# A change to a kernel

A Trainium2 kernel in raw Bass. Each change is traced through the code before it is run; then its result is given, and at the end why.

## The inputs

From the reference program:

~~~python
kernel_name = 'mk_decoder_preln_d1_seqx_r8_5eba38'
~~~

The reference program's inputs, by name, type and shape:

~~~text
x: float32 [2, 256, 512]
ctx_4096: float32 [2, 512, 512]
L0_attn_norm_w: float32 [512]
L0_attn_in_proj_w: float32 [18560, 512]
L0_attn_conv_w: float32 [10240, 4]
L0_attn_conv_b: float32 [10240]
L0_attn_dt_bias: float32 [128]
L0_attn_A_log: float32 [128]
L0_attn_Dp: float32 [128]
L0_attn_gnorm_w: float32 [8192]
L0_attn_out_proj_w: float32 [512, 8192]
L0_xattn_x1_scale: float32 [1]
L0_xattn_x1_zp: float32 [1]
L0_xattn_x2_scale: float32 [1]
L0_xattn_x2_zp: float32 [1]
L0_ffn_W: float32 [512, 512]
L0_ffn_b: float32 [512]
L0_ffn_A: float32 [512, 32]
L0_ffn_Bmat: float32 [32, 512]
L0_ffn_LiMEs: float32 [8, 32]
~~~

## The kernel

This version passes the check below. Parts that the changes do not touch are left out, as marked.

~~~python
import concourse.bass as bass
from concourse import mybir
from contextlib import ExitStack
D = 512
B, S = 2, 256
T = B * S
P = 128
TT = T // P
KT = D // P
HEADS, HD, GROUPS = 128, 64, 8
INNER = HEADS * HD
PAIRS = INNER // P
PPG = PAIRS // GROUPS
TAPS = 4
W_IN = 2 * KT * P
W_ALL = W_IN + D
# ... lines 17 to 19 left out
BC_ROW = BC_W + 2 * (TAPS + 1)
CTX = 512
EXPERTS, RANK = 8, 32
GATE = RANK + EXPERTS
# ... lines 24 to 28 left out
WARM_UP = 40
def late(count):
    return not isinstance(count, int) or count > 0
def build(nc, x_d, ctx_d, wdt_d, dtpar_d, normw_d, wmain_d, wbc_d, quant_d, wffn_d, ffnb_d,
# ... lines 33 to 36 left out
    with ExitStack() as ctx:
        def sb(name, shape, dt=f32):
            return ctx.enter_context(nc.sbuf_tensor(name, shape, dt))
        def sem(name):
            return ctx.enter_context(nc.semaphore(name))
        cs_dram = nc.dram_tensor("cs_rows", [HEADS, T], f32).ap()
        acc = sb("acc", [P, TT, D])
# ... lines 44 to 51 left out
        wout_lo = sb("wout_lo", [P, 4, D], f32r)
        bc_raw = sb("bc_raw", [P, BC_ROW])
# ... lines 54 to 59 left out
        conv = sb("conv", [P, T])
        conv_bc = sb("conv_bc", [P, T])
        hidT = sb("hidT", [P, 2, T])
        gate = sb("gate", [P, 2, T])
        bcT = sb("bcT", [P, 2, T])
# ... lines 65 to 72 left out
        rstd = sb("rstd", [P, TT])
        ident = sb("ident", [P, P])
# ... lines 75 to 82 left out
        mv = sb("mv", [P, TT, 2])
        qpar = sb("qpar", [P, 4])
        qinv = sb("qinv", [P, 2])
        qcon = sb("qcon", [P, 4])
        rowsum = sb("rowsum", [P, TT])
# ... lines 88 to 96 left out
        biasb = sb("biasb", [P, D])
        odd = sb("odd", [P, 1])
        limes = sb("limes", [EXPERTS, RANK])
        limesT = sb("limesT", [RANK, EXPERTS])
        ffn_small = sb("ffn_small", [P, 9, TT, EXPERTS])
# ... lines 102 to 105 left out
        residual = (yg[:, 0, :], yg[:, 1, :], sq[:, 0, :], sq[:, 1, :])
        wdt_hi, wdt_lo = y_hi[:, 0, :], y_lo[:, 0, :]
        dtT, csT = csb[:, 1, 0, :], csb[:, 1, 1, :]
        tmpA, tmpB, tmpC, onesT = csb[:, 2, 0, :], csb[:, 2, 1, :], csb[:, 3, 0, :], csb[:, 3, 1, :]
        qscaled = csb[:].rearrange("p r h t -> p (r h t)")[:, 0:TT * D].rearrange("p (t d) -> p t d", t=TT)
        ctxsum = csb[:].rearrange("p r h t -> p (r h t)")[:, TT * D:(TT + B) * D].rearrange("p (b d) -> p b d", b=B)
        qT = hidT[:].rearrange("p r t -> p (r t)").bitcast(bf16).rearrange("p (t d) -> p t d", t=TT)
        qround = gate[:].rearrange("p r t -> p (r t)").bitcast(bf16).rearrange("p (t d) -> p t d", t=TT)
        identb = sb("identb", [P, P], bf16)
        xT_hi, xT_lo = wout_hi, wout_lo
        zh = v[0:GATE, :]
        zp = conv[0:RANK, :]
        wT = conv_bc[0:EXPERTS, :]
        bmat = sqacc[0:RANK, :]
        zst = y_hi[0:3 * RANK, 0, :]
        bst = y_lo[0:3 * RANK, 0, :]
        def ctxq(n):
            return ctx_raw[:, n - 1, :].bitcast(bf16)[:, 0:D] if n else ctx_first[:]
        def wffn(k, lower):
            if k < 2:
                return (wbc_lo if lower else wbc_hi)[:, k * D:(k + 1) * D]
            return (wffn_lo if lower else wffn_hi)[:, (k - 2) * D:(k - 1) * D]
        ps_out = ctx.enter_context(nc.psum_tensor("ps_out", [P, TT, D], f32))
        ps_h = ctx.enter_context(nc.psum_tensor("ps_h", [P, T], f32))
        ps_z = ctx.enter_context(nc.psum_tensor("ps_z", [P, T], f32))
        ps_y = ctx.enter_context(nc.psum_tensor("ps_y", [P, T], f32))
# ... lines 132 to 138 stand in the diff
        pre_dve, pre_act, pre_pool, pre_pe = sem("pre_dve"), sem("pre_act"), sem("pre_pool"), sem("pre_pe")
        pe_hid, pe_gate, pe_bc, pe_cb = sem("pe_hid"), sem("pe_gate"), sem("pe_bc"), sem("pe_cb")
        pe_tr, pe_y, pe_out, pe_ss = sem("pe_tr"), sem("pe_y"), sem("pe_out"), sem("pe_ss")
        act_tap, act_hid, act_gate = sem("act_tap"), sem("act_hid"), sem("act_gate")
        act_tapbc, act_bc, act_exp = sem("act_tapbc"), sem("act_bc"), sem("act_exp")
        act_yhi, act_sq = sem("act_yhi"), sem("act_sq")
        dve_conv, dve_convbc, dve_hiddt = sem("dve_conv"), sem("dve_convbc"), sem("dve_hiddt")
        low_win, low_wout, low_wbc, dve_cb = sem("low_win"), sem("low_wout"), sem("low_wbc"), sem("dve_cb")
        dve_m, dve_v, dve_yg, dve_ylo = sem("dve_m"), sem("dve_v"), sem("dve_yg"), sem("dve_ylo")
        dve_ms, dve_acc, dve_sub = sem("dve_ms"), sem("dve_acc"), sem("dve_sub")
# ... lines 149 to 155 stand in the diff
        q_tr, q_copy, x_shift = sem("q_tr"), sem("q_copy"), sem("x_shift")
        x_mm, x_add, n_tr, n_hi, n_lo = sem("x_mm"), sem("x_add"), sem("n_tr"), sem("n_hi"), sem("n_lo")
        g_mm, g_copy, h_mm, bias_add = sem("g_mm"), sem("g_copy"), sem("h_mm"), sem("bias_add")
        mix_dve, mix_act, mix_pool, mix_pe = sem("mix_dve"), sem("mix_act"), sem("mix_pool"), sem("mix_pe")
        d_mm, y_done, h_turned = sem("d_mm"), sem("y_done"), sem("h_turned")
        def slots(eng, slot):
            for k in range(PPG):
                slot(eng, k, 0, k, True, False)
            with eng.Fori(1, GROUPS - 1) as g:
                for k in range(PPG):
                    slot(eng, PPG * g + k, g, k, False, False)
            for k in range(PPG):
                slot(eng, PPG * (GROUPS - 1) + k, GROUPS - 1, k, False, True)
        block = ctx.enter_context(nc.Block())
        @block.sync
        def _(eng):
# ... lines 172 to 183 stand in the diff
            eng.dma_start(limes[:], limes_d).then_inc(ffn_in, 16)
            eng.dma_start(limesT[:], limest_d).then_inc(ffn_in, 16)
            eng.wait_ge(pre_dve, DVE_CS)
            eng.dma_start(cs_dram, csT).then_inc(cs_out, 16)
            eng.wait_ge(cs_out, 16)
            def slot(eng, s, g, k, first, last):
                r = k % 4
                if not (first and k < 2):
                    if late(s - 3):
# ... lines 193 to 196 left out
                if late(s - 3):
                    eng.wait_ge(dve_sub, 8 * s - 24)
# ... lines 199 to 218 left out
        def _(eng):
# ... lines 220 to 227 left out
            eng.affine_select(out=causal[:, 0:P], in_=causal[:, 0:P], compare_op=ALU.is_ge, fill=0.0,
                              base=0, pattern=[[1, P]], channel_multiplier=-1).then_inc(pre_pool, 1)
            eng.affine_select(out=causal[:, S:S + P], in_=causal[:, S:S + P], compare_op=ALU.is_ge, fill=0.0,
                              base=0, pattern=[[1, P]], channel_multiplier=-1).then_inc(pre_pool, 1)
# ... lines 232 to 242 left out
            def lower_in(r4, r2, n):
                eng.wait_ge(pool_win, n)
                eng.tensor_tensor(win_lo[:, r2, :], w_raw[:, r4, 0:W_IN], win_hi[:, r2, :].bitcast(f32),
                                  ALU.subtract).then_inc(low_win, 1)
            def lower_out(r4, n):
                eng.wait_ge(pool_wout, n)
                eng.tensor_tensor(wout_lo[:, r4, :], w_raw[:, r4, W_IN:W_ALL], wout_hi[:, r4, :].bitcast(f32),
                                  ALU.subtract).then_inc(low_wout, 1)
            def lower_bc(n):
                eng.wait_ge(pool_wbc, n)
                eng.tensor_tensor(wbc_lo[:], bc_raw[:, 0:BC_W], wbc_hi[:].bitcast(f32),
                                  ALU.subtract).then_inc(low_wbc, 1)
            eng.wait_ge(bc_in, 16)
            eng.tensor_scalar(wbc_hi[:], bc_raw[:, 0:BC_W], 1.0, 0.0, ALU.mult, ALU.add).then_inc(pool_wbc, 1)
            eng.wait_ge(w_in[0], 16)
            split_in(0, 0)
            split_out(0)
            lower_bc(1)
# ... lines 261 to 267 stand in the diff
                eng.tensor_copy(cs_own[:, r2], cs_tok[:, :, ds(2 * s, 2)]).then_inc(pool_own, 1)
            own_sums(0, 0)
            def slot(eng, s, g, k, first, last):
                r2, r4 = k % 2, k % 4
                n4 = (k + 1) % 4
                if not (last and k == PPG - 1):
                    eng.wait_ge(w_in[n4], 16 * (2 * g + (k + 1) // 4 + 1))
                    if first and 0 < k < 3:
                        eng.wait_ge(pe_gate, s)
                    if late(s - 2):
                        eng.wait_ge(pe_out, s - 2)
                if k == 4:
                    eng.wait_ge(bc_in, 16 * (g + 2))
# ... lines 281 to 297 left out
            def sum_squares(s, g, k, first):
# ... lines 299 to 301 left out
                if k == 2:
                    if late(g):
                        eng.wait_ge(pe_ss, g)
                    eng.tensor_tensor(sqacc[:], sq[:, 0, :], sq[:, 1, :], ALU.add).then_inc(pool_sq, 1)
                else:
                    eng.wait_ge(pool_sq, (PPG - 1) * g + k - 2 if k else (PPG - 1) * (g - 1) + PPG - 2)
                    eng.tensor_tensor(sqacc[:], sqacc[:], sq[:, (k - 1) % 2, :], ALU.add).then_inc(pool_sq, 1)
            slots(eng, slot)
            eng.wait_ge(bc_in, 16 * (GROUPS + 2))
            eng.tensor_scalar(wffn_hi[:], bc_raw[:, 0:BC_W], 1.0, 0.0, ALU.mult, ALU.add).then_inc(pool_wbc, 1)
            eng.wait_ge(dve_ms, GROUPS)
            eng.tensor_tensor(rstd[:], ms[:], half_neg[:], ALU.pow).then_inc(pool_rstd, 1)
            eng.wait_ge(pool_wbc, GROUPS + 2)
            eng.tensor_tensor(wffn_lo[:], bc_raw[:, 0:BC_W], wffn_hi[:].bitcast(f32), ALU.subtract).then_inc(low_wbc, 1)
            def root(r, t):
# ... lines 317 to 331 stand in the diff
        @block.scalar
# ... lines 333 to 378 stand in the diff
                eng.activation(decay[:, r2].rearrange("p b h m -> p (b h m)"),
                               decay[:, r2].rearrange("p b h m -> p (b h m)"), ACT.Exp).then_inc(act_exp, 1)
                eng.wait_ge(dve_conv, 3 * s + 3)
                if late(s - 1):
                    eng.wait_ge(dve_v, s - 1)
                eng.activation(hidT[:, r2, :], conv[:], ACT.Silu).then_inc(act_hid, 1)
                eng.wait_ge(pe_gate, s + 1)
                if late(s - 1):
                    eng.wait_ge(dve_yg, s - 1)
                eng.activation(gate[:, r2, :], ps_z[:], ACT.Silu).then_inc(act_gate, 1)
                if not (first and k == 0):
                    finish_y(s, g, k, first)
            def finish_y(s, g, k, first):
                q2, q4 = (k - 1) % 2, (k - 1) % 4
                eng.wait_ge(dve_yg, s)
                if late(s - 2):
                    eng.wait_ge(pe_out, s - 2)
                eng.activation(y_hi[:, q2, :], yg[:, q2, :], ACT.Copy,
                               scale=w_raw[:, q4, W_ALL + 6:W_ALL + 7]).then_inc(act_yhi, 1)
                if not (first and k < 3):
                    gs, ks = (g, k - 3) if k >= 3 else (g - 1, k - 3 + PPG)
                    eng.wait_ge(pool_sq, (PPG - 1) * gs + max(ks, 1))
                eng.activation(sq[:, q2, :], yg[:, q2, :], ACT.Square).then_inc(act_sq, 1)
            slots(eng, slot)
# ... lines 403 to 408 stand in the diff
                eng.activation(qscaled[:, t, :], normed[:, t, :], ACT.Identity, bias=qpar[:, 1:2],
                               scale=qinv[:, 0:1]).then_inc(q_scaled, 1)
            def q_turned(t):
# ... lines 412 to 422 stand in the diff
            eng.activation(bst[0:RANK, :], bmat, ACT.Copy).then_inc(bst_done, 1)
            eng.activation(bst[2 * RANK:3 * RANK, :], bmat, ACT.Copy).then_inc(bst_done, 1)
# ... lines 425 to 442 stand in the diff
        @block.vector
        def _(eng):
            n_pre = [0]
            def pre(ins):
                n_pre[0] += 1
                ins.then_inc(pre_dve, 1)
            for t in range(TT):
                eng.wait_ge(x_in[t], 16)
                pre(eng.bn_stats(stats[:, t, :], acc[:, t, :]))
            for t in range(TT):
                eng.wait_ge(pre_dve, t + 1)
                pre(eng.bn_aggr(mv[:, t, :], stats[:, t, :]))
            eng.wait_ge(pre_dve, n_pre[0])
            pre(eng.tensor_scalar(lnv[:, 0, :], mv[:, :, 1], 1.0 + EPS_RMS, EPS * EPS_RMS, ALU.mult, ALU.add))
            pre(eng.tensor_scalar(ms[:], mv[:, :, 1], EPS, None, ALU.add))
            assert n_pre[0] == DVE_VAR
            eng.wait_ge(pre_act, 1)
            pre(eng.tensor_tensor(wdt_lo, wdt, wdt_hi.bitcast(f32), ALU.subtract))
            eng.wait_ge(pre_pool, 10)
            for t in range(TT):
                pre(eng.tensor_scalar(hnorm[:, t, :], acc[:, t, :], mv[:, t, 0:1], lnr[:, 0, t:t + 1],
                                      ALU.subtract, ALU.mult))
            assert n_pre[0] == DVE_H
            for k in range(KT):
                eng.wait_ge(pre_act, 2 + k)
# ... lines 468 to 480 stand in the diff
            eng.wait_ge(pre_dve, n_pre[0])
            pre(eng.scalar_tensor_tensor(out=tmpA, in0=tmpB, scalar=-1.0, in1=tmpA, op0=ALU.add, op1=ALU.subtract))
            def convolve(out, src, w, done, count):
                src_b = src.rearrange("p (b t) -> p b t", b=B)
                out_b = out.rearrange("p (b t) -> p b t", b=B)
                for n, back in enumerate((1, 2, 3)):
                    if n:
                        eng.wait_ge(done, count + n)
# ... lines 489 to 498 stand in the diff
            eng.wait_ge(pre_dve, n_pre[0])
            pre(eng.scalar_tensor_tensor(out=dtT, in0=dtT, scalar=0.0, in1=tmpC, op0=ALU.max, op1=ALU.add))
            eng.wait_ge(pre_dve, n_pre[0])
            eng.wait_ge(pre_act, 7)
            pre(eng.tensor_scalar(tmpA, dtT, negA[:], -1.0, ALU.mult, ALU.mult))
            eng.wait_ge(pre_dve, n_pre[0])
            for b in range(B):
# ... lines 506 to 517 stand in the diff
                    scale_hidden(s, k)
# ... lines 519 to 527 stand in the diff
                        eng.wait_ge(dve_m, s)
                    eng.wait_ge(pe_cb, 2 * g + 1)
                    eng.tensor_tensor(cbm[:, 1, :], (ps_y if first else ps_z)[:, 0:MJ], causal[:], ALU.mult).then_inc(dve_cb, 1)
                    eng.wait_ge(pe_cb, 2 * g + 2)
                    eng.tensor_tensor(cbm[:, 0, :], ps_t[:, 0:MJ], causal[:], ALU.mult).then_inc(dve_cb, 1)
                eng.wait_ge(act_tap, s + 1)
                convolve(conv[:], ps_h[:], w_raw[:, r4, W_ALL:W_ALL + TAPS], dve_conv, 3 * s)
                if k == 1 and not first:
                    mean_squares(g - 1)
                if first and k == 1:
                    eng.wait_ge(pre_pool, 11 + TT)
                if not (first and k == 0):
                    combine(s, k)
                eng.wait_ge(act_exp, s + 1)
                if k == 0:
                    eng.wait_ge(dve_cb, 2 * g + 2)
                eng.tensor_tensor(decay[:, r2], decay[:, r2], cbm[:].unsqueeze(2).broadcast_to([P, B, 2, MJ]),
# ... lines 545 to 556 stand in the diff
                                          ALU.add).then_inc(dve_half, 1)
                    eng.tensor_tensor(qcon[:, 2:3], qpar[:, 0:1], qpar[:, 2:3], ALU.mult).then_inc(dve_half, 1)
                    eng.wait_ge(dve_half, 5)
                    eng.tensor_scalar(qcon[:, 3:4], qcon[:, 0:1], qcon[:, 1:2], float(CTX), ALU.mult,
                                      ALU.mult).then_inc(dve_half, 1)
                    eng.wait_ge(ctx_in, 16)
                for n, (out, a, b, op0, op1) in enumerate((
                        (x, qinv[:, 1:2], qpar[:, 3:4], ALU.mult, ALU.add), (x, 0.0, 255.0, ALU.max, ALU.min),
                        (ctxq(k), ROUND, -(ROUND + CENTRE), ALU.add, ALU.add))):
                    if n:
                        eng.wait_ge(dve_ctx, 3 * k + n)
                    eng.tensor_scalar(out, x, a, b, op0, op1).then_inc(dve_ctx, 1)
# ... lines 569 to 610 left out
            def mean_squares(g):
                eng.wait_ge(pe_ss, g + 1)
                eng.tensor_scalar(ms[:], ps_t[:, 0:TT], 1.0 / (INNER // GROUPS), EPS_G, ALU.mult,
                                  ALU.add).then_inc(dve_ms, 1)
            def add_group(g):
                eng.wait_ge(pool_rstd, g + 1)
                eng.wait_ge(pe_out, PPG * (g + 1))
                for t in range(TT):
                    add_tile(t)
            def add_tile(t):
                eng.scalar_tensor_tensor(out=acc[:, t, :], in0=ps_out[:, t, :], scalar=rstd[:, t:t + 1],
                                         in1=acc[:, t, :], op0=ALU.mult, op1=ALU.add).then_inc(dve_acc, 1)
            slots(eng, slot)
            scale_hidden(PAIRS, 0)
            combine(PAIRS, 0)
            lower_y(PAIRS, 0)
            mean_squares(GROUPS - 1)
            eng.tensor_reduce(odd[:], ident[:].rearrange("p (n two) -> p n two", two=2)[:, :, 1], AX.X,
# ... lines 629 to 638 stand in the diff
                eng.bn_aggr(mv[:, t, :], stats[:, t, :]).then_inc(ln_step, 1)
                eng.wait_ge(ln_step, 2 * (TT * r + t) + 2)
                eng.tensor_scalar(lnv[:, r, t:t + 1], mv[:, t, 1:2], EPS, None, ALU.add).then_inc(ln_var, 1)
            def norm(r, t):
                eng.wait_ge(ln_root, TT * r + t + 1)
                if r:
                    eng.wait_ge(q_scaled, t + 1)
                eng.tensor_scalar(normed[:, t, :], acc[:, t, :], mv[:, t, 0:1], lnr[:, r, t:t + 1],
                                  ALU.subtract, ALU.mult).then_inc(ln_out, 1)
            def last_group(t):
                add_tile(t)
                eng.wait_ge(dve_acc, TT * (GROUPS - 1) + t + 1)
                variance(0, t)
            def quantise(t):
                eng.wait_ge(q_scaled, t + 1)
                eng.tensor_scalar(qscaled[:, t, :], qscaled[:, t, :], 0.0, 255.0, ALU.max, ALU.min).then_inc(q_step, 1)
                eng.wait_ge(q_step, t + 1)
# ... lines 656 to 669 stand in the diff
                eng.wait_ge(x_add, t + 1)
                variance(1, t)
            def n_lower(t):
                eng.wait_ge(n_hi, t + 1)
# ... lines 674 to 689 stand in the diff
            cross(1)
            norm(1, 0)
            quantise(3)
            norm(1, 1)
            cross(2)
            n_lower(0)
# ... lines 696 to 703 stand in the diff
            n_mix = [0]
            def mix(ins):
                n_mix[0] += 1
                ins.then_inc(mix_dve, 1)
            def settle():
                eng.wait_ge(mix_dve, n_mix[0])
# ... lines 710 to 718 stand in the diff
            settle()
            for n in range(2):
                mix(eng.tensor_reduce(ffn_one[:, 2, n:n + 1], (ab, wt)[n], AX.XY, ALU.max))
            settle()
            eng.wait_ge(dve_half, 7)
            mix(eng.tensor_scalar(ffn_one[:, 0, 0:2], ffn_one[:, 2, 0:2], odd[:], None, ALU.mult))
            assert n_mix[0] == MIX_ABS
            eng.wait_ge(mix_pool, 1)
            mix(eng.tensor_scalar(ffn_one[:, 3, 0:2], ffn_one[:, 1, 0:2], 1e-6, None, ALU.max))
# ... lines 728 to 777 left out
        def _(eng):
            mm = nc.tensor.matmul
            def tr(out, src, n=P):
                return nc.tensor.transpose(out, src, ident[:n, :n])
# ... lines 782 to 784 left out
            for t in range(TT):
                eng.wait_ge(pre_dve, DVE_H - TT + t + 1)
                for k in range(KT):
                    last = tr(ps_out[:, k, t * P:(t + 1) * P], hnorm[:, t, k * P:(k + 1) * P])
# ... lines 789 to 818 left out
            def slot(eng, s, g, k, first, last):
# ... lines 820 to 855 left out
                for t in range(TT):
                    done = tr(ps_t[:, t * P:(t + 1) * P], hidT[:, r2, t * P:(t + 1) * P])
                done.then_inc(pe_tr, 1)
                if k >= PPG - 2 and not last:
                    which = k - (PPG - 2)
# ... lines 861 to 864 left out
            def scan_heads(s, k):
# ... lines 866 to 870 left out
                for h in range(2):
                    for b in range(B):
# ... lines 873 to 875 left out
                        done = mm(out[:, P:S], hid_dt[:, q2, 2 * b + 1, h * HD:(h + 1) * HD],
                                  decay[:, q2, b, h, S:MJ], start=False, stop=True)
                done.then_inc(pe_y, 1)
            def project_out(s, g, k):
                pair, q2, q4 = (k - 2) % PPG, (k - 2) % 2, (k - 2) % 4
                eng.wait_ge(dve_ylo, s - 1)
                for t in range(TT):
                    if k == 2 and late(TT * g):
                        eng.wait_ge(dve_acc, TT * (g - 1) + t + 1)
                    for n, (y, w) in enumerate(((y_hi, wout_hi), (y_hi, wout_lo), (y_lo, wout_hi))):
                        done = mm(ps_out[:, t, :], y[:, q2, t * P:(t + 1) * P], w[:, q4, :],
                                  start=pair == 0 and n == 0, stop=pair == PPG - 1 and n == 2)
                done.then_inc(pe_out, 1)
            def sum_channels(g):
                eng.wait_ge(pool_sq, (PPG - 1) * (g + 1))
                for t in range(TT):
                    done = mm(ps_t[:, t:t + 1], sqacc[:, t * P:(t + 1) * P], ones[:], start=True, stop=True)
                done.then_inc(pe_ss, 1)
# ... lines 894 to 906 stand in the diff
            for b in range(B):
                for k in range(KT):
                    done = mm(work[2 + b][:], onesb[:], ctxq(b * KT + k), start=k == 0, stop=k == KT - 1)
                done.then_inc(c_mm, 1)
            def products(out, lower, upper, t):
                n = 0
                for x, part in ((xT_hi, upper), (xT_hi, lower), (xT_lo, upper)):
                    for k in range(KT):
                        done = mm(out, x[:, t, k * P:(k + 1) * P], part(k), start=n == 0, stop=n == 3 * KT - 1)
                        n += 1
                return done
            def turn_rounded(t):
                eng.wait_ge(q_round, t + 1)
                eng.wait_ge(dve_acc, TT * (GROUPS - 1) + t + 1)
                bank = ps_out[:, t, :].bitcast(bf16)
                for k in range(KT):
                    done = nc.tensor.transpose(bank[:, k * P:(k + 1) * P], qround[:, t, k * P:(k + 1) * P], identb[:])
                done.then_inc(q_tr, 1)
            def cross(t):
                eng.wait_ge(q_copy, t + 1)
                if t >= 2:
                    eng.wait_ge(c_sum, t - 1)
                for k in range(KT):
                    turned = qT[:, t, k * P:(k + 1) * P]
                    mm(work[t][:], turned, ctxq(t // 2 * KT + k), start=k == 0, stop=k == KT - 1)
                    done = mm(ps_out[:, t, D // 2:D // 2 + 1], turned, onesb[:, 0:1], start=k == 0, stop=k == KT - 1)
                done.then_inc(x_mm, 1)
            def turn_normed(t):
                eng.wait_ge(ln_out, TT + t + 1)
                for k in range(KT):
                    done = tr(ps_out[:, t, k * P:(k + 1) * P], normed[:, t, k * P:(k + 1) * P])
                done.then_inc(n_tr, 1)
            def gate_columns(t):
                eng.wait_ge(n_lo, t + 1)
                eng.wait_ge(gate_low, 1)
                n = 0
                for w, x in ((gate_hi, xT_hi), (gate_hi, xT_lo), (gate_lo, xT_hi)):
                    for k in range(KT):
                        done = mm(ps_out[0:GATE, t, 0:P], w[:, k, :], x[:, t, k * P:(k + 1) * P], start=n == 0,
                                  stop=n == 3 * KT - 1)
                        n += 1
                done.then_inc(g_mm, 1)
# ... lines 949 to 989 stand in the diff
            eng.wait_ge(bst_done, 2)
            for t in range(TT):
                mm(work[t][:], zst[:, t * P:(t + 1) * P], bst, start=False, stop=True,
                   skip_group_check=True).then_inc(d_mm, 1)
# ... lines 994 to 1004 stand in the diff
MIX_ABS = 7
MIX_LOGITS = MIX_ABS + 7
MIX_THRESH = MIX_LOGITS + 3 + TT + 1
MIX_WT = MIX_THRESH + 7
MIX_ZP = MIX_WT + 1
# ... lines 1010 to 1068 left out
~~~

## The check

Each version is built for the chip and then run in the instruction-level simulator with its race detector on. The run must end, and the outputs must be finite and agree with the reference within bounds. A version can fail by a data race, a semaphore race, a deadlock, NaN or inf, wrong values, a read of memory that it has not written, or a refusal by the build. The simulator fills memory that was never written with NaN and refuses most reads of bytes that still belong to an earlier tile.

## Change 1, to the kernel above

~~~diff
--- before.py
+++ after.py
@@ -132,7 +132,8 @@
         ps_t = ctx.enter_context(nc.psum_tensor("ps_t", [P, T], f32))
         work = (ps_h, ps_z, ps_y, ps_t)
         x_in = [sem(f"x_in{t}") for t in range(TT)]
-        wdt_in, pre_in, ctx_in, cs_out = sem("wdt_in"), sem("pre_in"), sem("ctx_in"), sem("cs_out")
+        wdt_in, pre_in, qpar_in, ctx_in = sem("wdt_in"), sem("pre_in"), sem("qpar_in"), sem("ctx_in")
+        cs_out = sem("cs_out")
         w_in = [sem(f"w_in{i}") for i in range(4)]
         csb_in = [sem(f"csb_in{i}") for i in range(4)]
         bc_in, ffn_in, bmat_in, stored = sem("bc_in"), sem("ffn_in"), sem("bmat_in"), sem("stored")
@@ -149,7 +150,7 @@
         pool_win, pool_wout, pool_wbc = sem("pool_win"), sem("pool_wout"), sem("pool_wbc")
         pool_own, pool_sq, pool_rstd = sem("pool_own"), sem("pool_sq"), sem("pool_rstd")
         dve_ctx, dve_half = sem("dve_ctx"), sem("dve_half")
-        c_mm, c_sum, r_sum = sem("c_mm"), sem("c_sum"), sem("r_sum")
+        c_mm, c_sum, r_sum, r_add = sem("c_mm"), sem("c_sum"), sem("r_sum"), sem("r_add")
         bst_done, bstlo_done, gate_split, gate_low = sem("bst_done"), sem("bstlo_done"), sem("gate_split"), sem("gate_low")
         ln_step, ln_var, ln_root, ln_out = sem("ln_step"), sem("ln_var"), sem("ln_root"), sem("ln_out")
         q_scaled, q_step, q_round = sem("q_scaled"), sem("q_step"), sem("q_round")
@@ -172,12 +173,12 @@
             for t in range(TT):
                 eng.dma_start(acc[:, t, :], x_d[t // 2, (t % 2) * P:(t % 2 + 1) * P, :]).then_inc(x_in[t], 16)
             eng.dma_start(wdt, wdt_d).then_inc(wdt_in, 16)
-            eng.dma_start(bc_raw[:], wbc_d[0]).then_inc(bc_in, 16)
             eng.dma_start(normw[:], normw_d).then_inc(pre_in, 16)
             eng.dma_start(dtpar[:], dtpar_d).then_inc(pre_in, 16)
+            eng.dma_start(bc_raw[:], wbc_d[0]).then_inc(bc_in, 16)
             eng.dma_start(w_raw[:, 0, :], wmain_d[0]).then_inc(w_in[0], 16)
             eng.dma_start(w_raw[:, 1, :], wmain_d[1]).then_inc(w_in[1], 16)
-            eng.dma_start(qpar[:], quant_d.rearrange("a n -> (a n)").partition_broadcast(P)).then_inc(pre_in, 16)
+            eng.dma_start(qpar[:], quant_d.rearrange("a n -> (a n)").partition_broadcast(P)).then_inc(qpar_in, 16)
             eng.dma_start(ctx_raw[:], ctx_d.rearrange("b (k p) d -> p (b k) d", p=P)).then_inc(ctx_in, 16)
             eng.dma_start(biasb[:], ffnb_d.rearrange("a n -> (a n)").partition_broadcast(P)).then_inc(ffn_in, 16)
             eng.dma_start(gate_raw[:], gate_d).then_inc(ffn_in, 16)
@@ -261,7 +262,7 @@
             lower_in(0, 0, 1)
             lower_out(0, 1)
             for t in range(TT):
-                eng.wait_ge(pre_dve, DVE_R - TT + t + 1)
+                eng.wait_ge(pre_dve, DVE_HT + t + 1)
                 eng.tensor_tensor(acc[:, t, :], acc[:, t, :], residual[t], ALU.add).then_inc(pre_pool, 1)
             eng.wait_ge(pre_act, ACT_TOK)
             def own_sums(s, r2):
@@ -317,15 +318,28 @@
                 eng.wait_ge(ln_var, TT * r + t + 1)
                 eng.tensor_tensor(lnr[:, r, t:t + 1], lnv[:, r, t:t + 1], half_neg[:, 0:1],
                                   ALU.pow).then_inc(ln_root, 1)
+            def shift(t):
+                eng.wait_ge(c_sum, 2)
+                eng.wait_ge(r_add, t + 1)
+                eng.tensor_tensor(qscaled[:, t, :], qscaled[:, t, :], ctxsum[:, t // 2, :], ALU.add).then_inc(x_shift, 1)
+            def add_bias(t):
+                eng.wait_ge(ffn_in, 64)
+                eng.wait_ge(ln_out, TT + t + 1)
+                eng.tensor_tensor(acc[:, t, :], acc[:, t, :], biasb[:], ALU.add).then_inc(bias_add, 1)
             for t in range(TT):
                 root(0, t)
             eng.wait_ge(gate_split, 1)
             eng.tensor_tensor(gate_lo[:], gate_raw[:], gate_hi[:].bitcast(f32), ALU.subtract).then_inc(gate_low, 1)
-            for t in range(TT):
-                root(1, t)
-                eng.wait_ge(ffn_in, 64)
-                eng.wait_ge(ln_out, TT + t + 1)
-                eng.tensor_tensor(acc[:, t, :], acc[:, t, :], biasb[:], ALU.add).then_inc(bias_add, 1)
+            shift(0)
+            root(1, 0)
+            shift(1)
+            root(1, 1)
+            shift(2)
+            root(1, 2)
+            shift(3)
+            root(1, 3)
+            for t in range(TT):
+                add_bias(t)
             eng.wait_ge(mix_dve, MIX_ABS)
             eng.partition_all_reduce(ffn_one[:, 1, 0:2], ffn_one[:, 0, 0:2], P,
                                      bass.bass_isa.ReduceOp.max).then_inc(mix_pool, 1)
@@ -333,46 +347,50 @@
         def _(eng):
             eng.wait_ge(wdt_in, 16)
             eng.activation(wdt_hi, wdt, ACT.Copy).then_inc(pre_act, 1)
-            eng.wait_ge(pre_in, 48)
+            eng.wait_ge(pre_in, 32)
             for k in range(KT):
                 eng.wait_ge(pre_pe, k + 1)
                 eng.activation(hT_hi[:, k, :], ps_out[:, k, :], ACT.Identity, scale=normw[:, k:k + 1]).then_inc(pre_act, 1)
             eng.wait_ge(pre_dve, DVE_ABS)
             eng.activation(tmpA, tmpA, ACT.Exp, scale=-1.0).then_inc(pre_act, 1)
             eng.activation(negA[:], dtpar[:, 1:2], ACT.Exp).then_inc(pre_act, 1)
-            def tap_bc(which, g, bank):
+            def tap_bc(which, g, bank, out):
                 base = BC_W + which * (TAPS + 1)
                 eng.wait_ge(pe_bc, 2 * g + which + 1)
-                if late(2 * g + which):
+                if late(2 * g):
                     eng.wait_ge(act_bc, 2 * g + which)
-                eng.activation(conv_bc[:], bank[:], ACT.Identity, bias=bc_raw[:, base + TAPS:base + TAPS + 1],
+                eng.activation(out[:], bank[:], ACT.Identity, bias=bc_raw[:, base + TAPS:base + TAPS + 1],
                                scale=bc_raw[:, base + TAPS - 1:base + TAPS]).then_inc(act_tapbc, 1)
-            def silu_bc(which, g):
+            def silu_bc(which, g, src):
                 eng.wait_ge(dve_convbc, 6 * g + 3 * which + 3)
                 if late(2 * g):
                     eng.wait_ge(pe_cb, 2 * g)
-                eng.activation(bcT[:, which, :], conv_bc[:], ACT.Silu).then_inc(act_bc, 1)
+                eng.activation(bcT[:, which, :], src[:], ACT.Silu).then_inc(act_bc, 1)
             eng.wait_ge(pre_dve, DVE_ONEP)
             eng.activation(tmpC, tmpB, ACT.Ln).then_inc(pre_act, 1)
-            tap_bc(0, 0, ps_z)
-            silu_bc(0, 0)
+            tap_bc(0, 0, ps_z, conv_bc)
+            tap_bc(1, 0, ps_y, conv)
+            silu_bc(0, 0, conv_bc)
             def slot(eng, s, g, k, first, last):
                 r2, r4 = k % 2, k % 4
                 if k == 0:
-                    tap_bc(1, g, ps_y if first else ps_z)
+                    if not first:
+                        tap_bc(1, g, ps_z, conv_bc)
                     if first:
                         eng.wait_ge(pre_pe, PE_TOK - 1)
                         eng.activation(dt_tok[:].rearrange("p t h -> p (t h)"), ps_out[:, 0, :], ACT.Copy).then_inc(pre_act, 1)
                         eng.wait_ge(pre_pe, PE_TOK)
                         eng.activation(cs_tok[:].rearrange("p t h -> p (t h)"), ps_out[:, 1, :], ACT.Copy).then_inc(pre_act, 1)
-                    silu_bc(1, g)
+                    silu_bc(1, g, conv if first else conv_bc)
                 if k == PPG - 1 and not last:
-                    tap_bc(0, g + 1, ps_z)
-                    silu_bc(0, g + 1)
+                    tap_bc(0, g + 1, ps_z, conv_bc)
+                    silu_bc(0, g + 1, conv_bc)
                 eng.wait_ge(pe_hid, s + 1)
                 eng.wait_ge(w_in[r4], 16 * (2 * g + k // 4 + 1))
                 if late(s):
                     eng.wait_ge(act_hid, s)
+                else:
+                    eng.wait_ge(act_bc, 2)
                 eng.activation(conv[:], ps_h[:], ACT.Identity, bias=w_raw[:, r4, W_ALL + 4:W_ALL + 5],
                                scale=w_raw[:, r4, W_ALL + 3:W_ALL + 4]).then_inc(act_tap, 1)
                 eng.wait_ge(dve_sub, 8 * s + 8)
@@ -403,6 +421,18 @@
             finish_y(PAIRS, GROUPS, 0, False)
             eng.wait_ge(ffn_in, 64)
             eng.activation(gate_hi[:], gate_raw[:], ACT.Copy).then_inc(gate_split, 1)
+            def column_sums(b):
+                eng.wait_ge(c_mm, b + 1)
+                eng.wait_ge(dve_sub, 8 * PAIRS)
+                eng.activation(ctxsum[:, b, :], work[2 + b][:], ACT.Identity, bias=qcon[:, 3:4],
+                               scale=qcon[:, 0:1]).then_inc(c_sum, 1)
+            def shifted(t):
+                eng.wait_ge(x_mm, t + 1)
+                eng.activation(rowsum[:, t:t + 1], ps_out[:, t, D // 2:D // 2 + 1], ACT.Copy,
+                               scale=qcon[:, 1:2]).then_inc(r_sum, 1)
+                eng.wait_ge(r_sum, t + 1)
+                eng.wait_ge(q_round, t + 1)
+                eng.activation(qscaled[:, t, :], work[t][:], ACT.Identity, bias=rowsum[:, t:t + 1]).then_inc(r_add, 1)
             def scaled(t):
                 eng.wait_ge(ln_out, t + 1)
                 eng.wait_ge(dve_sub, 8 * PAIRS)
@@ -412,11 +442,25 @@
                 eng.wait_ge(q_tr, t + 1)
                 eng.wait_ge(dve_v, PAIRS)
                 eng.activation(qT[:, t, :], ps_out[:, t, :].bitcast(bf16)[:, 0:D], ACT.Copy).then_inc(q_copy, 1)
-            for t in range(TT):
-                scaled(t)
-                if t:
-                    q_turned(t - 1)
-            q_turned(TT - 1)
+            def n_upper(t):
+                eng.wait_ge(n_tr, t + 1)
+                eng.activation(xT_hi[:, t, :], ps_out[:, t, :], ACT.Copy).then_inc(n_hi, 1)
+            column_sums(0)
+            column_sums(1)
+            scaled(0)
+            scaled(1)
+            q_turned(0)
+            shifted(0)
+            scaled(2)
+            q_turned(1)
+            shifted(1)
+            scaled(3)
+            q_turned(2)
+            shifted(2)
+            q_turned(3)
+            n_upper(0)
+            shifted(3)
+            n_upper(1)
             eng.wait_ge(bmat_in, 16)
             eng.wait_ge(dve_ylo, PAIRS)
             eng.wait_ge(pe_out, PAIRS)
@@ -425,18 +469,18 @@
             def gate_copy(t):
                 eng.wait_ge(g_mm, t + 1)
                 eng.activation(zh[:, t * P:(t + 1) * P], ps_out[0:GATE, t, 0:P], ACT.Copy).then_inc(g_copy, 1)
-            for t in range(TT):
-                eng.wait_ge(n_tr, t + 1)
-                eng.activation(xT_hi[:, t, :], ps_out[:, t, :], ACT.Copy).then_inc(n_hi, 1)
-                if t:
-                    gate_copy(t - 1)
-            gate_copy(TT - 1)
+            gate_copy(0)
+            n_upper(2)
+            gate_copy(1)
+            n_upper(3)
+            gate_copy(2)
+            gate_copy(3)
             eng.wait_ge(mix_dve, MIX_LOGITS)
             eng.activation(ffn_small[:, 3], ffn_small[:, 2], ACT.Exp).then_inc(mix_act, 1)
             eng.wait_ge(mix_dve, MIX_THRESH)
             eng.activation(ffn_small[:, 6], ffn_small[:, 5], ACT.Exp, scale=-2.0).then_inc(mix_act, 1)
             eng.wait_ge(mix_pe, 2)
-            eng.activation(wT, ps_y[0:EXPERTS, :], ACT.Copy).then_inc(mix_act, 1)
+            eng.activation(wT, ps_out[0:EXPERTS, 1, :], ACT.Copy).then_inc(mix_act, 1)
             eng.wait_ge(mix_dve, MIX_ZP)
             eng.activation(zst[0:RANK, :], zp, ACT.Copy).then_inc(mix_act, 1)
             eng.activation(zst[RANK:2 * RANK, :], zp, ACT.Copy).then_inc(mix_act, 1)
@@ -468,13 +512,18 @@
                 pre(eng.scalar_tensor_tensor(out=hT_lo[:, k, :], in0=ps_out[:, k, :], scalar=normw[:, k:k + 1],
                                              in1=hT_hi[:, k, :].bitcast(f32), op0=ALU.mult, op1=ALU.subtract))
             assert n_pre[0] == DVE_HT
+            eng.wait_ge(pre_pool, 11)
+            for t in range(TT):
+                pre(eng.tensor_scalar(residual[t], acc[:, t, :], mv[:, t, 0:1], rstd[:, t:t + 1],
+                                      ALU.subtract, ALU.mult))
+            pre(eng.memset(onesT, 1.0))
+            assert n_pre[0] == DVE_R
             eng.wait_ge(pre_pe, PE_DT)
             pre(eng.tensor_scalar(dtT, ps_h[:], dtpar[:, 0:1], None, ALU.add))
             assert n_pre[0] == DVE_V
             eng.wait_ge(pre_dve, n_pre[0])
             pre(eng.scalar_tensor_tensor(out=tmpA, in0=dtT, scalar=-1.0, in1=dtT, op0=ALU.mult, op1=ALU.max))
             assert n_pre[0] == DVE_ABS
-            pre(eng.memset(onesT, 1.0))
             eng.wait_ge(pre_act, 6)
             pre(eng.tensor_scalar(tmpB, tmpA, 1.0, None, ALU.add))
             assert n_pre[0] == DVE_ONEP
@@ -489,10 +538,10 @@
                     eng.scalar_tensor_tensor(out=out_b[:, :, back:], in0=src_b[:, :, 0:S - back],
                                              scalar=w[:, TAPS - 1 - back:TAPS - back], in1=out_b[:, :, back:],
                                              op0=ALU.mult, op1=ALU.add).then_inc(done, 1)
-            def conv_group(which, g, bank):
+            def conv_group(which, g, bank, out):
                 base = BC_W + which * (TAPS + 1)
                 eng.wait_ge(act_tapbc, 2 * g + which + 1)
-                convolve(conv_bc[:], bank[:], bc_raw[:, base:base + TAPS], dve_convbc, 6 * g + 3 * which)
+                convolve(out[:], bank[:], bc_raw[:, base:base + TAPS], dve_convbc, 6 * g + 3 * which)
             eng.wait_ge(pre_act, 8)
             eng.wait_ge(pre_dve, n_pre[0])
             pre(eng.tensor_tensor(tmpC, tmpC, tmpA, ALU.subtract))
@@ -506,12 +555,7 @@
                 pre(eng.tensor_tensor_scan(csT[:, b * S:(b + 1) * S], onesT[:, b * S:(b + 1) * S],
                                            tmpA[:, b * S:(b + 1) * S], 0.0, ALU.mult, ALU.add))
             assert n_pre[0] == DVE_CS
-            conv_group(0, 0, ps_z)
-            eng.wait_ge(pre_pool, 11)
-            for t in range(TT):
-                pre(eng.tensor_scalar(residual[t], acc[:, t, :], mv[:, t, 0:1], rstd[:, t:t + 1],
-                                      ALU.subtract, ALU.mult))
-            assert n_pre[0] == DVE_R
+            conv_group(0, 0, ps_z, conv_bc)
             def slot(eng, s, g, k, first, last):
                 r2, r4 = k % 2, k % 4
                 if not (first and k == 0):
@@ -519,9 +563,9 @@
                 if k == 2 and not first:
                     add_group(g - 1)
                 if k == PPG - 1 and not last:
-                    conv_group(0, g + 1, ps_z)
+                    conv_group(0, g + 1, ps_z, conv_bc)
                 if k == 0:
-                    conv_group(1, g, ps_y if first else ps_z)
+                    conv_group(1, g, *((ps_y, conv) if first else (ps_z, conv_bc)))
                 exponents(s, g, k)
                 if k == 0:
                     if late(s):
@@ -545,12 +589,14 @@
                                   ALU.mult).then_inc(dve_m, 1)
                 if not (first and k == 0):
                     lower_y(s, k)
-                if first:
-                    quantise_context(k)
+                if first and k:
+                    quantise_context(k - 1)
+                if last and k == PPG // 2:
+                    quantise_context(PPG - 1)
             def quantise_context(k):
                 x = ctx_raw[:, k, :]
                 if k == 0:
-                    eng.wait_ge(pre_in, 48)
+                    eng.wait_ge(qpar_in, 16)
                     for n in range(2):
                         eng.reciprocal(qinv[:, n:n + 1], qpar[:, 2 * n:2 * n + 1]).then_inc(dve_half, 1)
                         eng.tensor_scalar(qcon[:, n:n + 1], qpar[:, 2 * n + 1:2 * n + 2], -1.0, CENTRE, ALU.mult,
@@ -629,10 +675,6 @@
                               ALU.add).then_inc(dve_half, 1)
             eng.wait_ge(pool_rstd, GROUPS)
             eng.wait_ge(pe_out, PAIRS)
-            def column_sums(b):
-                eng.wait_ge(c_mm, b + 1)
-                eng.tensor_scalar(ctxsum[:, b, :], work[2 + b][:], qcon[:, 0:1], qcon[:, 3:4], ALU.mult,
-                                  ALU.add).then_inc(c_sum, 1)
             def variance(r, t):
                 eng.bn_stats(stats[:, t, :], acc[:, t, :]).then_inc(ln_step, 1)
                 eng.wait_ge(ln_step, 2 * (TT * r + t) + 1)
@@ -656,14 +698,6 @@
                 eng.tensor_scalar(qround[:, t, :], qscaled[:, t, :], ROUND, -(ROUND + CENTRE), ALU.add,
                                   ALU.add).then_inc(q_round, 1)
             def cross(t):
-                eng.wait_ge(x_mm, t + 1)
-                eng.tensor_scalar(rowsum[:, t:t + 1], ps_out[:, t, D // 2:D // 2 + 1], qcon[:, 1:2], None,
-                                  ALU.mult).then_inc(r_sum, 1)
-                eng.wait_ge(r_sum, t + 1)
-                eng.wait_ge(c_sum, 2)
-                eng.wait_ge(q_round, t + 1)
-                eng.scalar_tensor_tensor(out=qscaled[:, t, :], in0=work[t][:], scalar=rowsum[:, t:t + 1],
-                                         in1=ctxsum[:, t // 2, :], op0=ALU.add, op1=ALU.add).then_inc(x_shift, 1)
                 eng.wait_ge(x_shift, t + 1)
                 eng.scalar_tensor_tensor(out=acc[:, t, :], in0=qscaled[:, t, :], scalar=qcon[:, 2:3],
                                          in1=acc[:, t, :], op0=ALU.mult, op1=ALU.add).then_inc(x_add, 1)
@@ -674,16 +708,14 @@
                 eng.tensor_tensor(xT_lo[:, t, :], ps_out[:, t, :], xT_hi[:, t, :].bitcast(f32),
                                   ALU.subtract).then_inc(n_lo, 1)
             last_group(0)
-            column_sums(0)
+            last_group(1)
             norm(0, 0)
-            last_group(1)
-            column_sums(1)
+            last_group(2)
             norm(0, 1)
             quantise(0)
-            last_group(2)
+            last_group(3)
             norm(0, 2)
             quantise(1)
-            last_group(3)
             norm(0, 3)
             cross(0)
             quantise(2)
@@ -696,8 +728,8 @@
             norm(1, 2)
             cross(3)
             n_lower(1)
+            n_lower(2)
             norm(1, 3)
-            n_lower(2)
             eng.wait_ge(bst_done, 1)
             eng.tensor_tensor(bst[RANK:2 * RANK, :], bmat, bst[0:RANK, :].bitcast(f32), ALU.subtract).then_inc(bstlo_done, 1)
             n_lower(3)
@@ -710,9 +742,10 @@
             hs, dl, lg, ex, pr, df, sg, wt, ab = (ffn_small[:, i] for i in range(9))
             wide = [P, TT, EXPERTS]
             eng.wait_ge(mix_pe, 1)
-            mix(eng.tensor_tensor(hs, ps_t[:, 0:TT * EXPERTS].rearrange("p (t e) -> p t e", t=TT),
+            eng.wait_ge(h_turned, 1)
+            mix(eng.tensor_tensor(hs, ps_out[:, 2, 0:TT * EXPERTS].rearrange("p (t e) -> p t e", t=TT),
                                   biasb[:, 0:EXPERTS].unsqueeze(1).broadcast_to(wide), ALU.add))
-            mix(eng.tensor_copy(dl, ps_t[:, 64:64 + TT * EXPERTS].rearrange("p (t e) -> p t e", t=TT)))
+            mix(eng.tensor_copy(dl, ps_out[:, 3, 0:TT * EXPERTS].rearrange("p (t e) -> p t e", t=TT)))
             settle()
             for n, src in enumerate((hs, dl)):
                 mix(eng.scalar_tensor_tensor(out=(ab, wt)[n], in0=src, scalar=-1.0, in1=src, op0=ALU.mult, op1=ALU.max))
@@ -894,13 +927,13 @@
             slots(eng, slot)
             scan_heads(PAIRS, 0)
             project_out(PAIRS, GROUPS, 0)
+            project_out(PAIRS + 1, GROUPS, 1)
             eng.wait_ge(pool_sq, (PPG - 1) * GROUPS - 1)
             eng.wait_ge(act_sq, PAIRS)
             for t in range(TT):
                 mm(ps_t[:, t:t + 1], sqacc[:, t * P:(t + 1) * P], ones[:], start=True, stop=False)
                 done = mm(ps_t[:, t:t + 1], sq[:, (PAIRS - 1) % 2, t * P:(t + 1) * P], ones[:], start=False, stop=True)
             done.then_inc(pe_ss, 1)
-            project_out(PAIRS + 1, GROUPS, 1)
             eng.wait_ge(dve_ctx, 3 * PPG)
             eng.wait_ge(dve_v, PAIRS)
             eng.wait_ge(dve_ms, GROUPS)
@@ -949,41 +982,45 @@
             def ffn(t):
                 eng.wait_ge(x_add, t + 1)
                 eng.wait_ge(low_wbc, GROUPS + 2)
-                if t == TT - 1:
-                    eng.wait_ge(mix_dve, 2)
                 products(work[t][:], lambda k: wffn(k, True), lambda k: wffn(k, False), t).then_inc(h_mm, 1)
-            for t in range(TT):
-                turn_rounded(t)
-                if t:
-                    cross(t - 1)
-            cross(TT - 1)
-            for t in range(TT):
-                turn_normed(t)
-                if t:
-                    gate_columns(t - 1)
+            for _ in range(WARM_UP):
+                mm(ps_h[:, 0:P], identb[:], identb[:], start=True, stop=True)
+            turn_rounded(0)
+            cross(0)
+            turn_rounded(1)
+            cross(1)
+            turn_rounded(2)
+            cross(2)
+            turn_rounded(3)
+            turn_normed(0)
+            cross(3)
+            turn_normed(1)
+            gate_columns(0)
+            turn_normed(2)
             ffn(0)
-            gate_columns(TT - 1)
+            gate_columns(1)
+            turn_normed(3)
+            gate_columns(2)
+            gate_columns(3)
             eng.wait_ge(g_copy, TT)
-            eng.wait_ge(x_add, TT)
-            for t in range(TT):
-                tr_out = ps_t[:, t * EXPERTS:(t + 1) * EXPERTS]
-                done = nc.tensor.transpose(tr_out, zh[RANK:GATE, t * P:(t + 1) * P], ident[RANK:GATE, RANK:GATE])
+            for t in range(TT):
+                done = nc.tensor.transpose(ps_out[:, 2, t * EXPERTS:(t + 1) * EXPERTS], zh[RANK:GATE, t * P:(t + 1) * P],
+                                           ident[RANK:GATE, RANK:GATE])
             done.then_inc(h_turned, 1)
-            eng.wait_ge(h_turned, 1)
-            for t in range(TT):
-                done = mm(ps_t[:, 64 + t * EXPERTS:64 + (t + 1) * EXPERTS], zh[0:RANK, t * P:(t + 1) * P], limesT[:],
+            for t in range(TT):
+                done = mm(ps_out[:, 3, t * EXPERTS:(t + 1) * EXPERTS], zh[0:RANK, t * P:(t + 1) * P], limesT[:],
                           start=True, stop=True)
             done.then_inc(mix_pe, 1)
             ffn(1)
-            ffn(3)
+            ffn(2)
             eng.wait_ge(mix_dve, MIX_WT)
             for t in range(TT):
-                done = tr(ps_y[0:EXPERTS, t * P:(t + 1) * P], ffn_small[:, 7, t, :])
+                done = tr(ps_out[0:EXPERTS, 1, t * P:(t + 1) * P], ffn_small[:, 7, t, :])
             done.then_inc(mix_pe, 1)
             eng.wait_ge(mix_act, 3)
             anchors = wT.rearrange("e (a two) -> e a two", two=2)[:, :, 1:2].broadcast_to([EXPERTS, T // 2, 2])
             mm(ps_out[0:RANK, 0, :], limes[:], anchors, start=True, stop=True).then_inc(mix_pe, 1)
-            ffn(2)
+            ffn(3)
             eng.wait_ge(mix_dve, MIX_ZP + 1)
             eng.wait_ge(mix_act, 5)
             eng.wait_ge(bstlo_done, 1)
@@ -994,11 +1031,11 @@
 DVE_VAR = 2 * TT + 2
 DVE_H = DVE_VAR + 1 + TT
 DVE_HT = DVE_H + KT
-DVE_V = DVE_HT + 1
+DVE_R = DVE_HT + TT + 1
+DVE_V = DVE_R + 1
 DVE_ABS = DVE_V + 1
-DVE_ONEP = DVE_ABS + 2
+DVE_ONEP = DVE_ABS + 1
 DVE_CS = DVE_ONEP + 4 + B
-DVE_R = DVE_CS + TT
 PE_DT = KT + 1
 PE_TOK = PE_DT + 2
 ACT_TOK = KT + 6
~~~

### Trace

1. Hunks in order.
- Semaphores: `qpar_in` and `r_add` are new.
- Sync: the `bc_raw` load moves behind `normw` and `dtpar`; `qpar` counts on `qpar_in`.
- Pool: the residual add waits for `DVE_HT + t + 1`. The tail gains `shift(t)` on `qscaled`/`ctxsum`, and `add_bias` moves last.
- Scalar: `pre_in` goes to 32. `tap_bc`/`silu_bc` take a buffer, and (1,0) uses `conv`. `column_sums`, `shifted` and `n_upper` are interleaved, and `wT` reads `ps_out` bank 1.
- Vector: residual and `onesT` come early, the context work shifts by one slot, and `column_sums` and the first half of `cross` leave. The tail is reordered, and hs/dl are read from banks 2 and 3.
- PE: `project_out(PAIRS+1)` precedes the sum of squares. Warm-up matmuls write `ps_h`. The tail is interleaved, the small outputs go to `ps_out` banks 1 to 3, and `ffn` runs 0,1,2,3.
- Constants: DVE_R, DVE_V and DVE_ONEP change.

2. Counts on `pre_dve`. DVE_VAR=10, DVE_H=15, DVE_HT=19. Four residuals and the memset give 24, and DVE_R=19+4+1=24. dtT gives 25, abs 26, tmpB 27=DVE_ONEP. Four more instructions and two scans give 33=DVE_CS. Every assert holds. Pool's add of tile t waits for 20+t, exactly the instruction that wrote `residual[t]`.

3. Can the early residual hang on `pre_pool` 11? Its producer is in left-out lines. The printed chain shows 10 needed for `lnr` and 12 to 15 made by the residual adds (`wait_ge(pre_pool, 11 + TT)`), so 11 comes before them. Its natural input `ms` is ready at DVE_VAR. No printed line ties it to a later DVE count. `hnorm` has been turned by PE before the residual writes `yg` and `sq`, since hT_lo waits on `pre_act`, which waits on `pre_pe`.

4. Who still relies on `pre_in` 48? Only two loads now feed it, and ACT waits 32 for `normw` and `dtpar`. Vector waits `qpar_in` 16. ACT reads `qpar[:, 1:2]` in `scaled` only after `dve_sub` 512, raised by Vector long after that wait, so the load is ordered. A further waiter in the left-out lines is not visible.

5. `conv` in group 0. tap_bc(1,0) writes `conv` after `pe_bc` 2. conv_group(1,0) waits `act_tapbc` 2, and its three steps end at `dve_convbc` 6. silu_bc(1,0) waits 6 and raises `act_bc` to 2. Slot 0's tap overwrites `conv` after `wait_ge(act_bc, 2)`. At g=1, tap_bc(0,1) waits `act_bc` 2; in the middle loop `late(2*g)` is true for a register. Could the earlier tap 1 block ACT? It needs only `pe_bc` 2. The token transposes need DVE_CS, which needs `pre_act` 8, and the Ln is issued before both taps. Whether the second bc product waits on ACT is in left-out lines.

6. Context work. Slots k=1..7 of group 0 run chunks 0..6, and the last group's k=4 runs chunk 7. `dve_ctx` therefore counts 21 and then 24, and the inner waits 3k+n stay in step. PE waits 24 before the column products. `ctxq(7)` overwrites half of `ctx_raw[6]`, whose last read was counted at 21, and the wait for 23 covers it.

7. PE end of scan. project_out(65) waits `dve_ylo` 64, which comes from lower_y(64). That stands before mean_squares on Vector, so no circle through `pe_ss` arises.

8. `column_sums` on ACT. It reads `work[2]`=ps_y and `work[3]`=ps_t after `c_mm`. It writes csb columns 2048 to 3071 after `dve_sub` 512, when all decay reads are over. `qcon` was written by earlier Vector instructions; Vector is strict FIFO and its queue completes them ahead of that count through the intervening waits. Identity with scale `qcon0` and bias `qcon3` is the removed formula. Cross(2) waits `c_sum` 1 and cross(3) waits 2, so neither bank is overwritten while read.

9. `shifted`, `shift`, `cross`. ACT writes `rowsum`, waits `r_sum` t+1 and `q_round` t+1, then rewrites `qscaled[t]`. Pool waits `c_sum` 2 and `r_add` t+1, and Vector waits `x_shift` t+1. The sum is unchanged apart from rounding order. Pool touches SBUF only. Is the `ps_out` column read before turn_normed(t) overwrites the bank? PE waits `ln_out` 5+t, from norm(1,t), which follows cross(t), hence `r_add` and `r_sum`. Ordered.

10. Circular wait in the tail, run by hand. Vector: LG0, LG1, N00, LG2, N01, Q0, LG3, N02, Q1, N03, C0. ACT reaches S1 with `ln_out` 2, turns tile 0 after Q0, and shifted(0) follows PE cross(0). Pool shift(0) frees C0. Q2 has `q_scaled` 3. C1 needs shift(1), behind root(1,0), which has `ln_var` 5 from C0. N10 and Q3 follow; S3 needs `ln_out` 4. PE turn_rounded(3) takes `q_round` 4, and turn_normed(0) takes `ln_out` 5, already reached. N11, C2, n_lower(0), N12 and C3 follow: shift(2), root(1,2) and shift(3) each find their count. No hold-up so far.

11. n_lower(2) now stands before norm(1,3). It needs `n_hi` 3, so n_upper(2), behind gate_copy(0) on ACT. PE gate_columns(0) needs `n_lo` 1, and turn_normed(2) needs `ln_out` 7 from N12. Neither needs N13. n_upper(3) stands behind gate_copy(1), which needs gate_columns(1) with `n_lo` 2. Then turn_normed(3) has `ln_out` 8. Everything drains.

12. xT aliases `wout_hi`/`wout_lo`, and n_upper(0) now runs before ACT's `pe_out` wait. It waits `n_tr` 1, raised by PE after project_out(65). The Trainium skill's TensorE page states that matmuls complete in program order, so the old weights are no longer being read.

13. Warm-up into `ps_h`. PE has waited `dve_v` 64, past the last convolve, and cross(0) rewrites the bank with start=True on the same queue. bf16 operands into fp32 PSUM are legal. The writer of `identb` is in left-out lines.

14. Banks 1 to 3. `g_copy` 4 means ACT has read every gate result, and `n_lo` 4 was waited by gate_columns(3). hs in bank 2 and dl in bank 3 are read after `h_turned` 1 and `mix_pe` 1. The weight transposes write bank 1 after MIX_WT, and ACT reads after `mix_pe` 2. The anchors use bank 0. The removed waits guarded `ps_t` and `ps_y`, which no longer carry these values. `work[t]` now holds only ffn(t), so the final start=False matmul finds its bits set. In the Trainium skill's PSUM account a `first_mm` in the same bank clears them, and so does a transpose of 2-byte elements; neither comes between.

15. The removed `x_add` TT wait: ffn(t) waits `x_add` t+1 itself. `n_lo` was waited for each tile before its ffn. `mix_dve` counts still give MIX_ABS=7. add_bias(t) waits `ln_out` 5+t, the last read of the unbiased tile.

16. Weighing. No printed fault was met. The riskiest new access is ACT's rewrite of `qscaled[t]` with Pool's addition on top, closed by `wait_ge(q_round, t + 1)` and `wait_ge(r_add, t + 1)`. The next is `conv` shared in group 0, closed by `wait_ge(act_bc, 2)`. What remains uncertain is left-out waits and aliases. The forecast is a pass.

Verdict before the run: it passes the check (chance of passing: 85 in 100).

### Result

The version failed with a data race.

~~~text
RaceCondition: Single-core race (core 0)
READ(wout_lo) without proper synchronization with prior op WRITE(wout_lo) which is Pool instruction #418, but this READ is only synchronized with Pool instructions through #417.
Prior Instruction I-797 :  PL TensorTensor wait:S[pool_wout]>=64 out=[dt.float32r@wout_lo_set+1536:[[2048, 128], [1, 512]]] in=[dt.float32@w_raw_set+5656:[[6176, 128], [1, 512]], dt.float32@wout_hi_set+1536:[[2048, 128], [1, 512]]] op=AluOpType.subtract  update:S[low_wout]++1
Current Instruction I-4422 :  PE Matmult out=[dt.float32@ps_out_set:[[2048, 128], [1, 512]]] in=[dt.float32r@wout_lo_set+1536:[[2048, 128], [1, 512]], dt.float32r@y_hi_set+512:[[1024, 128], [1, 128]]] start_tensor_calc=False stop_tensor_calc=False tile_size=(128, 128) tile_position=(0, 0) 
~~~

## Trying a fix

PE reads `wout_lo` at offset 1536, slot 3. Its other operand is `y_hi` at offset 512, buffer 1. In the tail only `project_out(PAIRS + 1, GROUPS, 1)` gives q4 = (1 - 2) % 4 = 3 and q2 = 1. The writer, Pool instruction #418, is `lower_out` for pair 63, which waits `pool_wout` 64 and raises `low_wout`; PE is covered only through #417. `project_out` itself waits only for `dve_ylo`. Earlier pairs are likely covered by a later slot's left-out wait, but pair 63 has no later slot. Before the change `wait_ge(pool_sq, (PPG - 1) * GROUPS - 1)`, which counts later Pool work, stood in front of this call. The change moved the call above it. PE needs the completion of #418. Waiting on its own count, `low_wout` = PAIRS, supplies that and keeps the new order.

~~~diff
--- before.py
+++ after.py
@@ -928,4 +928,5 @@
             scan_heads(PAIRS, 0)
             project_out(PAIRS, GROUPS, 0)
+            eng.wait_ge(low_wout, PAIRS)
             project_out(PAIRS + 1, GROUPS, 1)
             eng.wait_ge(pool_sq, (PPG - 1) * GROUPS - 1)
~~~

`lower_out` raises `low_wout` once per pair, the first with `lower_out(0, 1)`, so pair 63 makes it 64 = PAIRS and nothing raises it later. The wait covers #418 and the `wout_hi` write that #418 waited for. Pool's last lowering needs only earlier `pe_out` counts, so no circle is expected. The main risk is a second fault in the rearranged tail that the early stop hid; the printed waits there show none. Chance of passing: 86 in 100.

The patched version passed the check.

The run confirms that the wait on `low_wout` cures this fault in the simulator; the patched version was not run on a chip. It keeps the new order and adds only the missing dependency. A wait inside `project_out` would serve too. That Pool's sum of squares stands after `lower_out`, and that `low_wout` rises once per pair, rest on left-out lines. "needs only earlier `pe_out` counts" is false: the last lowering also needs `w_in[n4]` and `pool_wout`. "`project_out` itself waits only for `dve_ylo`" holds for this call, but not for every one: where k is 2, past group 0, the function also waits for `dve_acc`.

## Why change 1 failed

The deciding rule comes from the Trainium skill's overview: engines run in parallel and synchronize only through semaphores. A matmul therefore needs a wait that reaches the last writer of each operand. Before the change the wait for the sum of squares gave that cover, though it was written for `sqacc`. On a chip the matmul could take old or half-written low weights, and timing may hide it.

The trace in hindsight. Step 7 stopped short. It stated "project_out(65) waits `dve_ylo` 64" and asked only whether a circle through `pe_ss` arises. It never listed what the moved call had stood behind. The printed matmul also reads `w[:, q4, :]` for `wout_hi` and `wout_lo`, and `lower_out` announces those low weights by `low_wout`, which no printed PE line of the failing version awaits. Asking what then ties PE to Pool's last `lower_out` would have exposed pair 63.

Step 12 treated project_out(65) as the last reader of the weights and checked only the later overwrite, not the earlier write. Step 16 therefore left this access out of its list of risks, and its forecast of a pass was false. The counts of steps 2, 5, 6 and 8 recount correctly.

To carry over. When a call is moved above waits on its own engine, list what it reads and what it writes, and find the wait or explicit drain, direct or through other engines, that covers the last writer of each operand read and the last users of each place written (here PE's own earlier matmuls apart, which complete in program order). A wait serving another buffer may have been the only cover, above all for the last trip after a pipelined loop.
